# A change to a kernel

A Trainium2 kernel in Tile. Each change is traced through the code before it is run; then its result is given, and at the end why.

## The inputs

From the reference program:

~~~python
kernel_name = 'mk_sandwich_d1_jaxref_r4_b7be8c'
~~~

The reference program's inputs, by name, type and shape:

~~~text
L0_attn_x: float32 [2, 4096, 256]
L0_attn_W_in: float32 [1024, 256]
L0_attn_W_x: float32 [34, 512]
L0_attn_W_dt: float32 [512, 1]
L0_attn_b_dt: float32 [512]
L0_attn_A_log: float32 [512, 16]
L0_attn_B_bias: float32 [16]
L0_attn_C_bias: float32 [16]
L0_attn_B_norm_w: float32 [16]
L0_attn_C_norm_w: float32 [16]
L0_attn_rope_freqs: float32 [8]
L0_attn_D: float32 [512]
L0_attn_W_out: float32 [256, 512]
L0_ffn_ln1_g: float32 [256]
L0_ffn_ln1_b: float32 [256]
L0_ffn_w1: float32 [1024, 256]
L0_ffn_b1: float32 [1024]
L0_ffn_ln2_g: float32 [1024]
L0_ffn_ln2_b: float32 [1024]
L0_ffn_w2: float32 [256, 1024]
L0_ffn_b2: float32 [256]
~~~

## The kernel

This version passes the check below. Parts that the changes do not touch are left out, as marked.

~~~python
from contextlib import ExitStack
import concourse.bass as bass
import concourse.tile as tile
from concourse import mybir
from concourse.masks import make_identity
from concourse._compat import with_exitstack
F32 = mybir.dt.float32
AF = mybir.ActivationFunctionType
ALU = mybir.AluOpType
AX = mybir.AxisListType
PSUM = bass.MemoryType.PSUM
P = 128
G = 32
T = 512
NC4 = T // P
DM = 256
DI = 512
NJ = DI // P
NS = 16
NG = P // G
NQ = NS // NG
HID = 1024
NH = HID // P
LN_EPS = 1e-5
# ... lines 25 to 32 left out
def mamba_ffn_kernel(
    ctx: ExitStack,
    tc: tile.TileContext,
    x: bass.AP,
    w_inT: bass.AP,
    w_xT: bass.AP,
    w_dt: bass.AP,
    b_dt: bass.AP,
    a_log: bass.AP,
    b_bias: bass.AP,
    c_bias: bass.AP,
    b_norm: bass.AP,
    c_norm: bass.AP,
    rope_freqs: bass.AP,
    d_skip: bass.AP,
    w_outT: bass.AP,
    ln1_g: bass.AP,
    ln1_b: bass.AP,
    w1T: bass.AP,
    b1: bass.AP,
    ln2_g: bass.AP,
    ln2_b: bass.AP,
    w2T: bass.AP,
    b2: bass.AP,
    out: bass.AP,
):
    nc = tc.nc
    B, L, _ = x.shape
    NBLK = L // T
    NB = B * NBLK
    const = ctx.enter_context(tc.tile_pool(name="const", bufs=1))
    small = ctx.enter_context(tc.tile_pool(name="small", bufs=2))
    p1 = ctx.enter_context(tc.tile_pool(name="p1", bufs=1))
    scan = ctx.enter_context(tc.tile_pool(name="scan", bufs=2))
    ps_da = ctx.enter_context(tc.tile_pool(name="ps_da", bufs=4, space=PSUM))
    ps_y = ctx.enter_context(tc.tile_pool(name="ps_y", bufs=1, space=PSUM))
    ps_mm = ctx.enter_context(tc.tile_pool(name="ps_mm", bufs=2, space=PSUM))
    ps_ff = ctx.enter_context(tc.tile_pool(name="ps_ff", bufs=1, space=PSUM))
    ctx.enter_context(tc.manual_schedule())
    special = nc.scalar.activation
    def mm_tile(shape, name):
        return ps_mm.tile(shape, F32, tag="mm", name=name)
    def tokens(ap, k):
# ... lines 76 to 85 stand in the diff
    nc.vector.tensor_scalar_mul(nident, ident, -1.0)
    fold = const.tile([P, G], F32, name="fold")
    nc.vector.tensor_add(fold, ident[:, 0:G], ident[:, G : 2 * G])
    nc.vector.tensor_add(fold, fold, ident[:, 2 * G : 3 * G])
# ... lines 90 to 101 stand in the diff
    nc.scalar.dma_start(wx, w_xT.rearrange("(j p) s -> p j s", p=P))
    wo = const.tile([P, NJ, DM], F32, name="wo")
    nc.gpsimd.dma_start(wo, w_outT.rearrange("(j p) m -> p j m", p=P))
    def column(src, n, name):
# ... lines 106 to 114 stand in the diff
    g2 = column(ln2_g, NH, "g2")
    lb2 = column(ln2_b, NH, "lb2")
    b1c = column(b1, NH, "b1c")
    bcbias = const.tile([P, 2, NS], F32, name="bcbias")
    nc.gpsimd.dma_start(bcbias[:, 0, :], b_bias.partition_broadcast(P))
    nc.gpsimd.dma_start(bcbias[:, 1, :], c_bias.partition_broadcast(P))
    bcnorm = const.tile([P, 2, NS], F32, name="bcnorm")
    nc.gpsimd.dma_start(bcnorm[:, 0, :], b_norm.partition_broadcast(P))
    nc.gpsimd.dma_start(bcnorm[:, 1, :], c_norm.partition_broadcast(P))
    b2bc = const.tile([P, DM], F32, name="b2bc")
    nc.gpsimd.dma_start(b2bc, b2.partition_broadcast(P))
    aneg = const.tile([P, NJ, NQ, NG], F32, name="aneg")
    for n in range(NG):
        for j in range(NJ):
            nc.sync.dma_start(
                aneg[n * G : (n + 1) * G, j],
                bass.AP(
                    tensor=a_log.tensor,
                    offset=a_log.offset + j * P * NS + n,
                    ap=[[NS, G], [NG, NQ], [G * NS, NG], [1, 1]],
                ),
            )
    freqs = const.tile([P, NS // 2], F32, name="freqs")
    nc.gpsimd.dma_start(freqs, rope_freqs.partition_broadcast(P))
    def decay_rates():
        special(aneg, aneg, AF.Exp)
        nc.vector.tensor_scalar(aneg, aneg, -1.0, -A_FLOOR, ALU.mult, ALU.min)
    def centre_out():
        wom = small.tile([P, NJ], F32, tag="rows", name="wom")
        nc.vector.tensor_reduce(wom, wo, AX.X, ALU.add)
        nc.vector.tensor_scalar_mul(wom, wom, 1.0 / DM)
        for j in range(NJ):
            nc.vector.tensor_scalar_sub(wo[:, j, :], wo[:, j, :], wom[:, j : j + 1])
    w1q = const.tile([P, 2, HID], F32, name="w1q")
    w2q = const.tile([P, NH, DM + 1], F32, name="w2q")
    def ternary(src, wide, nk, width):
# ... lines 151 to 153 left out
        def load():
            nc.sync.dma_start(
                w.rearrange("p (k n) -> p k n", k=nk), src.rearrange("(k p) n -> p k n", p=P)
            )
        def magnitude():
            rows = small.tile([P, 1], F32, tag="rows", name="rows")
            nc.scalar.activation(q, w, AF.Abs, accum_out=rows)
            t["rows"] = rows
        def total():
            tot = mm_tile([P, 1], "tot")
            nc.tensor.matmul(tot, lhsT=ones, rhs=t["rows"], start=True, stop=True)
            t["tot"] = tot
        def scales():
            mean = small.tile([P, 1], F32, tag="mean", name="mean")
            nc.vector.tensor_scalar(mean, t["tot"], 1.0 / (DM * HID), 1e-5, ALU.mult, ALU.max)
            t["scale"] = small.tile([P, 1], F32, tag="scale", name="scale")
            nc.vector.reciprocal(t["scale"], mean)
            t["inv"] = small.tile([P, 1], F32, tag="inv", name="inv")
            nc.vector.reciprocal(t["inv"], t["scale"])
        def round_():
            nc.vector.tensor_scalar(q, w, t["scale"], ROUND, ALU.mult, ALU.add)
            nc.vector.tensor_scalar(q, q, ROUND, -1.0, ALU.subtract, ALU.max)
        def clip():
            nc.vector.tensor_scalar(q, q, 1.0, t["inv"], ALU.min, ALU.mult)
# ... lines 178 to 181 left out
        return w.rearrange("p (k n) -> p k n", k=nk), [
            load, magnitude, total, scales, round_, clip, apart, together,
        ]
    def weights_1(wide):
        w, steps = ternary(w1T, wide, 2, HID)
        t = {}
        def offsets():
            t["pb"] = mm_tile([P, NH], "pb1")
            for f in range(NH):
# ... lines 191 to 203 left out
    def weights_2(wide):
        w, steps = ternary(w2T, wide, NH, DM)
        t = {}
        def offsets():
            t["pb"] = mm_tile([P, DM], "pb2")
            for f in range(NH):
                nc.tensor.matmul(
                    t["pb"],
                    lhsT=lb2[:, f : f + 1].to_broadcast([P, P]),
                    rhs=w[:, f, :],
                    start=(f == 0),
                    stop=(f == NH - 1),
                )
        def gains():
            nc.vector.tensor_add(b2bc, t["pb"], b2bc)
            for f in range(NH):
                nc.vector.tensor_scalar_mul(w[:, f, :], w[:, f, :], g2[:, f : f + 1])
        def hidden_mean():
            t["pm"] = mm_tile([P, DM], "pm")
            for f in range(NH):
                nc.tensor.matmul(
                    t["pm"], lhsT=ones, rhs=w[:, f, :], start=(f == 0), stop=(f == NH - 1)
                )
        def centre():
            m = p1.tile([P, DM], F32, tag="junk", name="m2")
            nc.vector.tensor_scalar_mul(m, t["pm"], 1.0 / HID)
            nc.vector.tensor_sub(w, w, m[:, None, :].to_broadcast([P, NH, DM]))
        def output_mean():
            wm = small.tile([P, NH + 1], F32, tag="wm", name="wm", bufs=1)
            nc.vector.tensor_reduce(wm[:, 0:NH], w, AX.X, ALU.add)
            nc.vector.tensor_reduce(wm[:, NH : NH + 1], b2bc, AX.X, ALU.add)
            nc.vector.tensor_scalar_mul(wm, wm, 1.0 / DM)
            t["wm"] = wm
        def finish():
            wm = t["wm"]
            for f in range(NH):
                nc.vector.tensor_scalar_sub(w2q[:, f, 0:DM], w[:, f, :], wm[:, f : f + 1])
            nc.vector.tensor_scalar_sub(b2bc, b2bc, wm[:, NH : NH + 1])
# ... lines 242 to 248 stand in the diff
            self.src, self.scale, self.eps, self.name = src, scale, eps, name
            self.mv = small.tile([P, NC4, 2], F32, tag="mv", name=f"mv_{name}")
            self.st = small.tile([P, NC4, 6], F32, tag="st", name=f"st_{name}")
        def stats(self, cs):
            for c in cs:
# ... lines 254 to 266 stand in the diff
                nc.scalar.activation(
                    self.o[:, c, :],
                    self.src[:, c, :],
                    AF.Identity,
                    bias=self.nm[:, c : c + 1],
                    scale=self.rs[:, c : c + 1],
                )
        def turn(self, kk):
            if kk == 0:
                self.oT = p1.tile([P, 2, T], F32, tag="oT", name=f"oT_{self.name}")
                self.pt = {}
            self.pt[kk] = mm_tile([P, T], f"pt_{self.name}_{kk}")
            for c in range(NC4):
                nc.tensor.transpose(
                    self.pt[kk][:, c * P : (c + 1) * P],
                    self.o[:, c, kk * P : (kk + 1) * P],
                    ident,
                )
        def evict(self, kk):
            nc.scalar.copy(self.oT[:, kk, :], self.pt[kk])
    class Block:
        pass
    def new_block(k):
        s = Block()
# ... lines 291 to 299 stand in the diff
        for kk in range(2):
            nc.tensor.matmul(
                s.pz[e],
                lhsT=wi[:, kk, e * P : (e + 1) * P],
                rhs=s.na.oT[:, kk, :],
                start=(kk == 0),
                stop=(kk == 1),
            )
    def keep(s, e):
        if e == 0:
            s.xp = p1.tile([P, NJ, T], F32, tag="xp", name=f"xp_{s.k}")
            s.zs = {}
        if e >= NJ:
            s.zs[e - NJ] = p1.tile([P, T], F32, tag="zs", name=f"zs_{s.k}_{e - NJ}", bufs=8)
        nc.scalar.copy(s.xp[:, e, :] if e < NJ else s.zs[e - NJ], s.pz.pop(e))
    def silu_x(s):
        special(s.xp, s.xp, AF.Silu)
        s.xlast = small.tile([P, NJ], F32, tag="xlast", name=f"xlast_{s.k}")
        nc.scalar.copy(s.xlast, s.xp[:, :, T - 1])
    def silu_z(s, js):
        for j in js:
            special(s.zs[j], s.zs[j], AF.Silu)
    def bc_project(s, cs):
        if cs[0] == 0:
            s.pbc = ps_ff.tile([P, NC4, 2 * NS + 2], F32, tag="ff", name=f"pbc_{s.k}")
        for c in cs:
            for j in range(NJ):
                nc.tensor.matmul(
                    s.pbc[:, c, :],
                    lhsT=s.xp[:, j, c * P : (c + 1) * P],
                    rhs=wx[:, j, :],
                    start=(j == 0),
# ... lines 332 to 346 stand in the diff
        nc.vector.tensor_scalar_max(s.lam, s.pbc[:, :, 2 * NS + 1], -87.0)
        s.bc = small.tile([P, NC4, 2, NS], F32, tag="bc", name=f"bc_{k}")
        nc.vector.tensor_add(
            s.bc,
            s.pbc[:, :, 0 : 2 * NS].rearrange("p c (s n) -> p c s n", s=2),
            bcbias[:, None, :, :].to_broadcast([P, NC4, 2, NS]),
        )
    def bc_square(s):
        special(s.lam, s.lam, AF.Exp, scale=-1.0)
# ... lines 356 to 365 stand in the diff
    def bc_scale(s):
        flat = s.bc.rearrange("p c s n -> p (c s) n")
        nc.gpsimd.tensor_mul(flat, flat, s.ms[:, :, None].to_broadcast([P, NC4 * 2, NS]))
        nc.gpsimd.tensor_mul(s.bc, s.bc, bcnorm[:, None, :, :].to_broadcast([P, NC4, 2, NS]))
# ... lines 370 to 417 stand in the diff
        nc.vector.tensor_scalar_sub(tn, turns, ROUND)
        for part in (PI2_HI, PI2_MID, PI2_LO):
            nc.vector.scalar_tensor_tensor(ang, tn, -part, ang, ALU.mult, ALU.add)
        nc.vector.tensor_scalar(s.ang, ang, -3.1415925, 3.1415925, ALU.max, ALU.min)
    def sines(s):
        k = s.k
        s.sn = small.tile([P, NC4, H], F32, tag="sn", name=f"sn_{k}")
        s.cs = small.tile([P, NC4, H], F32, tag="cs", name=f"cs_{k}")
        special(s.sn, s.ang, AF.Sin)
        special(s.cs, s.ang, AF.Sin, scale=0.5)
    def rotate_a(s):
        k, sn, cs = s.k, s.sn, s.cs
        nc.gpsimd.tensor_mul(cs, cs, cs)
        nc.gpsimd.tensor_scalar(cs, cs, -2.0, 1.0, ALU.mult, ALU.add)
        pairs = s.bc.rearrange("p c s (h two) -> p c s h two", two=2)
        ve, vo = pairs[:, :, :, :, 0], pairs[:, :, :, :, 1]
        snb = sn[:, :, None, :].to_broadcast([P, NC4, 2, H])
        csb = cs[:, :, None, :].to_broadcast([P, NC4, 2, H])
        s.tt = [
            small.tile([P, NC4, 2, H], F32, tag=f"t{i}", name=f"t{i}_{k}", bufs=1)
            for i in range(4)
        ]
        nc.gpsimd.tensor_mul(s.tt[0], ve, csb)
        nc.gpsimd.tensor_mul(s.tt[1], vo, snb)
        nc.gpsimd.tensor_mul(s.tt[2], ve, snb)
# ... lines 443 to 450 stand in the diff
        nc.gpsimd.tensor_mul(s.bdotc, s.rot[:, :, 0:NS], s.rot[:, :, NS : 2 * NS])
# ... lines 452 to 499 stand in the diff
        for m in range(2):
            t = scan.tile([P, T], F32, tag="bc"[m], name=f"{'bc'[m]}_{s.k}_{q}", bufs=5)
            for n in range(NG):
                nc.sync.dma_start(
                    t[n * G : (n + 1) * G, :],
                    s.bc_d[m * NS + NG * q + n, :].partition_broadcast(G),
                )
            pair.append(t)
        s.bcq[q] = pair
    def load_last(s):
        s.blast = scan.tile([P, NQ], F32, tag="blast", name=f"blast_{s.k}")
        for n in range(NG):
            nc.sync.dma_start(
                s.blast[n * G : (n + 1) * G, :],
                bass.AP(
                    tensor=s.bc_d.tensor,
                    offset=s.bc_d.offset + n * T + T - 1,
                    ap=[[0, G], [NG * T, NQ], [1, 1]],
# ... lines 518 to 531 stand in the diff
        if s.first:
            s.ini[j] = None
            return
# ... lines 535 to 541 stand in the diff
        s.ini[j] = ini
    das, us, prs, late = {}, {}, {}, []
    def unit_da(s, j, q, c):
        da = ps_da.tile([P, T], F32, tag="da", name=f"da_{s.k}_{j}_{q}_{c}")
        special(da, s.ch[j, "dtr"][:, c, :], AF.Exp, scale=aneg[:, j, q, c : c + 1])
# ... lines 547 to 553 stand in the diff
        da, u = das.pop((s.k, j, q, c)), us.pop((s.k, j, q, c))
        ini = 0.0 if s.ini[j] is None else s.ini[j][:, q, c : c + 1]
        last = s.hl[:, j, q, c : c + 1]
        pr = scan.tile([P, T], F32, tag="pr", name=f"pr_{name}", bufs=6)
        prs[s.k, j, q, c] = pr
        if c < 2:
            nc.vector.tensor_tensor_scan(da, da, u, ini, ALU.mult, ALU.add)
            nc.vector.tensor_mul(pr, da, s.bcq[q][1])
            nc.vector.tensor_copy(last, da[:, T - 1 : T])
        else:
            g = scan.tile([P, T], F32, tag="g", name=f"g_{name}", bufs=3)
            nc.vector.tensor_tensor_scan(g, da, u, ini, ALU.mult, ALU.add)
            def product():
                nc.gpsimd.tensor_mul(pr, g, s.bcq[q][1])
                nc.scalar.copy(last, g[:, T - 1 : T])
            late.append(product)
    def sum_states(s, j, q):
        if q == 0:
            s.y = ps_y.tile([P, T], F32, tag="y", name=f"y_{s.k}_{j}")
            nc.tensor.matmul(s.y, lhsT=nident, rhs=s.dx[j], start=True, stop=False)
        for c in range(NG):
            nc.tensor.matmul(
                s.y[c * G : (c + 1) * G, :],
                lhsT=fold,
                rhs=prs.pop((s.k, j, q, c)),
                start=False,
                stop=(q == NQ - 1),
# ... lines 581 to 583 left out
    def out_project(s, h):
        s.p2[h] = mm_tile([P, 2, DM], f"po_{s.k}_{h}")
        for i in range(2):
            c = 2 * h + i
            for j in range(NJ):
                nc.tensor.matmul(
                    s.p2[h][:, i, :],
# ... lines 591 to 593 left out
                    stop=(j == NJ - 1),
                )
    def out_square(s, h):
        ss = small.tile([P, 2], F32, tag="ss", name=f"ss_{s.k}_{h}")
        for i in range(2):
            junk = p1.tile([P, DM], F32, tag="junk", name=f"junk_{s.k}_{h}_{i}")
            nc.scalar.activation(junk, s.p2[h][:, i, :], AF.Square, accum_out=ss[:, i : i + 1])
        s.ff["ss", h] = ss
    def out_power(s, h):
        s.ff["rs", h] = small.tile([P, 2], F32, tag="rso", name=f"rso_{s.k}_{h}")
        power(s.ff["rs", h], s.ff["ss", h], 1.0 / DM, LN_EPS)
    def residual(s, h):
        po, rs = s.p2.pop(h), s.ff["rs", h]
        for i in range(2):
            xc = s.x[:, 2 * h + i, :]
            nc.vector.scalar_tensor_tensor(xc, po[:, i, :], rs[:, i : i + 1], xc, ALU.mult, ALU.add)
    def ffn_1(s, f):
        s.ph[f] = mm_tile([P, T], f"ph_{s.k}_{f}")
        for kk in range(2):
            nc.tensor.matmul(
                s.ph[f],
                lhsT=w1q[:, kk, f * P : (f + 1) * P],
                rhs=s.nh.oT[:, kk, :],
# ... lines 617 to 619 left out
    def ffn_keep(s, f):
        if f == 0:
            s.h1 = p1.tile([P, NH, T], F32, tag="h1", name=f"h1_{s.k}")
        nc.scalar.activation(s.h1[:, f, :], s.ph.pop(f), AF.Identity, bias=b1c[:, f : f + 1])
    def gelu(s):
        for h in range(2):
            fs = slice(4 * h, 4 * h + 4)
            special(s.h1[:, fs, :], s.h1[:, fs, :], AF.Gelu)
    def ffn_2(s, c):
        po = ps_ff.tile([P, DM + 1 + P], F32, tag="ff", name=f"pf_{s.k}_{c}")
        for f in range(NH):
            gT = s.h1[:, f, c * P : (c + 1) * P]
            nc.tensor.matmul(
                po[:, 0 : DM + 1],
                lhsT=gT,
                rhs=w2q[:, f, :],
                start=(f == 0),
                stop=(f == NH - 1),
                skip_group_check=True,
            )
            nc.tensor.matmul(
                po[:, DM + 1 :],
                lhsT=gT,
                rhs=gT,
                start=False,
                stop=(f == NH - 1),
                skip_group_check=True,
            )
        s.ff["po"] = po
    def ffn_sums(s, c):
        k, po = s.k, s.ff["po"]
        junk = p1.tile([P, DM], F32, tag="junk", name=f"junk2_{k}_{c}")
        ss = small.tile([P, 2], F32, tag="ssf", name=f"ssf_{k}_{c}")
# ... lines 653 to 663 stand in the diff
        o = s.o2[:, c, :]
        nc.vector.scalar_tensor_tensor(
            o, s.ff["po"][:, 0:DM], s.ff["rs"], b2bc, ALU.mult, ALU.add
        )
    def ffn_square(s, c):
        s.ff["so"] = small.tile([P, 1], F32, tag="so", name=f"so_{s.k}_{c}")
        junk = p1.tile([P, DM], F32, tag="junk", name=f"junk_{s.k}_{c}")
        nc.scalar.activation(junk, s.o2[:, c, :], AF.Square, accum_out=s.ff["so"])
    def ffn_power(s, c):
        s.ff["rg"] = small.tile([P, 1], F32, tag="rsg", name=f"rsg_{s.k}_{c}")
        power(s.ff["rg"], s.ff["so"], 1.0 / DM, LN_EPS)
    def finish(s, c):
        nc.vector.scalar_tensor_tensor(
            s.x[:, c, :], s.o2[:, c, :], s.ff["rg"], s.x[:, c, :], ALU.mult, ALU.add
        )
        if c == NC4 - 1:
            nc.sync.dma_start(tokens(out, s.k), s.x)
    def plan_ahead(s, prev):
        t = []
        def at(u, f, *args):
            t.append((u, len(t), lambda: f(*args)))
        def begin():
            s.na = Norm(s.xpre, 1.0, LN_EPS, f"a{s.k}")
        at(0, begin)
# ... lines 688 to 694 stand in the diff
        at(8, lambda: s.na.turn(1))
        at(9, lambda: s.na.evict(0))
        at(10, lambda: s.na.evict(1))
        for e in range(2 * NJ):
            at(11 + e, project, s, e)
            at(12 + e, keep, s, e)
        at(17, silu_x, s)
        at(19, bc_project, s, (0, 1))
        at(20, bc_project, s, (2, 3))
# ... lines 704 to 740 stand in the diff
        return sorted(t, key=lambda p: p[:2])
    def plan_behind(s):
        t = []
        def at(u, f, *args):
            t.append((u, len(t), lambda: f(*args)))
        def begin():
            s.x = x_load(s.k, "xpost")
        def norm():
            s.nh = Norm(s.x, 1.0 + LN_EPS, LN_EPS * LN_EPS, f"h{s.k}")
        at(0, begin)
        for h in range(2):
            at(5 + 2 * h, out_project, s, h)
            at(8 + 2 * h, out_square, s, h)
            at(9 + 2 * h, out_power, s, h)
            at(11 + 2 * h, residual, s, h)
        at(12, norm)
# ... lines 757 to 763 stand in the diff
        at(21, lambda: s.nh.turn(1))
# ... lines 765 to 775 stand in the diff
            at(u + 6, ffn_square, s, c)
            at(u + 7, ffn_power, s, c)
            at(u + 9, finish, s, c)
        return sorted(t, key=lambda p: p[:2])
    def plan_weights():
# ... lines 781 to 787 stand in the diff
    issued = {"da": 0, "u": 0}
    def ahead(m, what, make):
        while issued[what] < min(m, len(units)):
            k, j, q, c = units[issued[what]]
            make(blocks[k], j, q, c)
            issued[what] += 1
    def run(plans, unit):
        for plan in plans:
            while plan and plan[0][0] <= unit:
                plan.pop(0)[2]()
    blocks = {0: new_block(0)}
# ... lines 799 to 805 stand in the diff
        if k + 1 < NB:
            nxt = blocks[k + 1] = new_block(k + 1)
            nxt.xpre = xnext
            plans.append(plan_ahead(nxt, cur))
        plans.append(plan_behind(prev) if prev is not None else plan_weights())
        for m in range(NU):
            j, q, c = m // (NQ * NG), m // NG % NQ, m % NG
            if q == 0 and c == 0:
                if j == 0:
                    initial(cur, prev, 0)
                if j < NJ - 1:
                    load_ch(cur, j + 1, "dtr")
                    load_ch(cur, j + 1, "vr")
            if q == NQ - 1 and c == 0 and j < NJ - 1:
                initial(cur, prev, j + 1)
            base = k * NU + m
            ahead(base + 4, "da", unit_da)
            ahead(base + 5, "u", unit_u)
            for f in late:
                f()
            late.clear()
            unit_scan(cur, j, q, c)
            if c == 2 and base > NG:
                kk, jj, qq, _ = units[base - 2 - NG]
                sum_states(blocks[kk], jj, qq)
            if c == 0 and base > 2 * NG:
                kk, jj, qq, _ = units[base - 2 * NG]
# ... lines 833 to 840 stand in the diff
        f()
    sum_states(cur, NJ - 1, NQ - 1)
    gate(cur, NJ - 1)
    run([plan_behind(cur)], 2 * NU)
_INS = [
    ("L0_attn_x", False),
    ("L0_attn_W_in", True),
    ("L0_attn_W_x", True),
    ("L0_attn_W_dt", False),
    ("L0_attn_b_dt", False),
    ("L0_attn_A_log", False),
    ("L0_attn_B_bias", False),
    ("L0_attn_C_bias", False),
    ("L0_attn_B_norm_w", False),
    ("L0_attn_C_norm_w", False),
    ("L0_attn_rope_freqs", False),
    ("L0_attn_D", False),
    ("L0_attn_W_out", True),
    ("L0_ffn_ln1_g", False),
    ("L0_ffn_ln1_b", False),
    ("L0_ffn_w1", True),
    ("L0_ffn_b1", False),
    ("L0_ffn_ln2_g", False),
# ... lines 864 to 867 left out
def kernel(**inputs):
# ... lines 869 to 875 left out
    for name, turned in _INS:
        a = _np.asarray(inputs[name])
        a = _np.ascontiguousarray(a.T if turned else a)
        arrays[f"in_{name}_dram"] = a
        args.append(nc.dram_tensor(f"in_{name}_dram", a.shape, _mybir.dt.from_np(a.dtype), kind="ExternalInput").ap())
    shape = arrays["in_L0_attn_x_dram"].shape
    args.append(nc.dram_tensor("out_0_dram", shape, F32, kind="ExternalOutput").ap())
# ... lines 883 to 886 left out
~~~

## The check

Each version is built for the chip and then run in the instruction-level simulator with its race detector on. The run must end, and the outputs must be finite and agree with the reference within bounds. A version can fail by a data race, a semaphore race, a deadlock, NaN or inf, wrong values, a read of memory that it has not written, or a refusal by the build. The simulator fills memory that was never written with NaN and refuses most reads of bytes that still belong to an earlier tile. Tile gives a tile its slot at its first write; tiles of one tag take their slots in the order in which the code first writes them, while other ready work may be reordered; a deadlock over slots is found when the kernel is built.

## Change 1, to the kernel above

~~~diff
--- before.py
+++ after.py
@@ -76,10 +76,14 @@
         b, t0 = k // NBLK, (k % NBLK) * T
         return ap[b, t0 : t0 + T, :].rearrange("(c p) d -> p c d", p=P)
     def x_load(k, tag):
-        xt = p1.tile([P, NC4, DM], F32, tag=tag, name=f"{tag}_{k}")
+        if tag == "h1":
+            xt = p1.tile([P, NH, T], F32, tag="h1", name=f"xpre_{k}")
+            xt = xt[:, 0:2, :].rearrange("p a (b d) -> p (a b) d", d=DM)
+        else:
+            xt = p1.tile([P, NC4, DM], F32, tag=tag, name=f"{tag}_{k}")
         nc.sync.dma_start(xt, tokens(x, k))
         return xt
-    xpre0 = x_load(0, "xpre")
+    xpre0 = x_load(0, "h1")
     ident = const.tile([P, P], F32, name="ident")
     make_identity(nc, ident)
     nident = const.tile([P, P], F32, name="nident")
@@ -90,12 +94,40 @@
     nc.vector.tensor_add(fold, fold, ident[:, 3 * G : 4 * G])
     ones = const.tile([P, P], F32, name="ones")
     nc.gpsimd.memset(ones, 1.0)
-    meancol = const.tile([P, 1], F32, name="meancol")
-    nc.gpsimd.memset(meancol, 1.0 / DI)
     mhalf = const.tile([P, 8], F32, name="mhalf")
     nc.gpsimd.memset(mhalf, -0.5)
-    rtmp = const.tile([P, 2, T + 1], F32, name="rtmp")
-    nc.gpsimd.memset(rtmp, 0.0)
+    zcol = const.tile([P, 1], F32, name="zcol")
+    nc.gpsimd.memset(zcol, 0.0)
+    def ones_where(name, base):
+        t = const.tile([P, P], F32, name=name)
+        nc.gpsimd.memset(t, 0.0)
+        nc.gpsimd.affine_select(
+            out=t,
+            in_=t,
+            compare_op=ALU.not_equal,
+            fill=1.0,
+            base=base,
+            pattern=[[-1, P]],
+            channel_multiplier=1,
+        )
+        return t
+    shift = ones_where("shift", 1)
+    wrap = ones_where("wrap", 1 - P)
+    upto = const.tile([P, P], F32, name="upto")
+    nc.gpsimd.affine_select(
+        out=upto,
+        in_=ones,
+        compare_op=ALU.is_ge,
+        fill=0.0,
+        base=0,
+        pattern=[[1, P]],
+        channel_multiplier=-1,
+    )
+    dtrow = const.tile([2, T], F32, name="dtrow")
+    nc.gpsimd.memset(dtrow, 1.0)
+    wbdt = const.tile([2, DI], F32, name="wbdt")
+    nc.sync.dma_start(wbdt[0:1, :], w_dt.rearrange("d o -> o d"))
+    nc.sync.dma_start(wbdt[1:2, :], b_dt[None, :])
     wi = const.tile([P, 2, 2 * DI], F32, name="wi")
     nc.sync.dma_start(wi, w_inT.rearrange("(k p) e -> p k e", p=P))
     wx = const.tile([P, NJ, 2 * NS + 2], F32, name="wx")
@@ -106,9 +138,6 @@
         t = const.tile([P, n], F32, name=name)
         nc.scalar.dma_start(t, src.rearrange("(j p) -> p j", p=P))
         return t
-    wdt = const.tile([P, NJ], F32, name="wdt")
-    nc.scalar.dma_start(wdt, w_dt.rearrange("(j p) o -> p (j o)", p=P))
-    bdt = column(b_dt, NJ, "bdt")
     dsk = column(d_skip, NJ, "dsk")
     g1 = column(ln1_g, 2, "g1")
     lb1 = column(ln1_b, 2, "lb1")
@@ -242,7 +271,7 @@
             nc.vector.memset(w2q[:, :, DM : DM + 1], 1.0)
         return steps + [offsets, gains, hidden_mean, centre, output_mean, finish]
     def power(dst, src, scale, eps):
-        nc.vector.tensor_scalar(dst, src, scale, eps, ALU.mult, ALU.add)
+        nc.gpsimd.tensor_scalar(dst, src, scale, eps, ALU.mult, ALU.add)
         nc.gpsimd.tensor_tensor(dst, dst, mhalf[:, : dst.shape[1]], ALU.pow)
     class Norm:
         def __init__(self, src, scale, eps, name):
@@ -254,13 +283,11 @@
                 nc.vector.bn_stats(self.st[:, c, :], self.src[:, c, :])
                 nc.vector.bn_aggr(self.mv[:, c, :], self.st[:, c, :])
         def power(self):
+            self.nm = small.tile([P, NC4], F32, tag="nm", name=f"nm_{self.name}")
+            nc.gpsimd.tensor_scalar(self.nm, self.mv[:, :, 0], -1.0, None, ALU.mult)
             self.rs = small.tile([P, NC4], F32, tag="rs", name=f"rs_{self.name}")
             power(self.rs, self.mv[:, :, 1], self.scale, self.eps)
-        def shift(self):
-            self.nm = small.tile([P, NC4], F32, tag="nm", name=f"nm_{self.name}")
-            nc.vector.scalar_tensor_tensor(
-                self.nm, self.mv[:, :, 0], -1.0, self.rs, ALU.mult, ALU.mult
-            )
+            nc.gpsimd.tensor_mul(self.nm, self.nm, self.rs)
             self.o = p1.tile([P, NC4, DM], F32, tag="o", name=f"o_{self.name}")
         def apply(self, cs):
             for c in cs:
@@ -291,9 +318,10 @@
         s.k, s.first = k, k % NBLK == 0
         s.bc_d = tc.dram_tile([2 * NS, T], F32, name=f"bc_d_{k}")
         s.dt_d = tc.dram_tile([DI, T], F32, name=f"dt_d_{k}")
-        s.v_d = tc.dram_tile([DI, T + 1], F32, name=f"v_d_{k}")
-        s.pz, s.dt, s.dx, s.vs, s.ph, s.bcq, s.ch, s.ini = {}, {}, {}, {}, {}, {}, {}, {}
-        s.p2, s.ff = {}, {}
+        s.v_d = tc.dram_tile([DI, T], F32, name=f"v_d_{k}")
+        s.c4_d = tc.dram_tile([DI], F32, name=f"c4_d_{k}")
+        s.pz, s.dtT, s.dx, s.vs, s.ph, s.bcq, s.ch, s.ini = {}, {}, {}, {}, {}, {}, {}, {}
+        s.p2, s.ff, s.pq, s.ps = {}, {}, {}, {}
         return s
     def project(s, e):
         s.pz[e] = mm_tile([P, T], f"pz_{s.k}_{e}")
@@ -332,15 +360,23 @@
                     stop=(j == NJ - 1),
                 )
     def dt_project(s):
-        s.pdt = ps_ff.tile([P, T], F32, tag="ff", name=f"pdt_{s.k}")
+        s.pdt = ps_ff.tile([1, T], F32, tag="ff", name=f"pdt_{s.k}")
         for j in range(NJ):
             nc.tensor.matmul(
                 s.pdt,
-                lhsT=wx[:, j, 2 * NS : 2 * NS + 1].to_broadcast([P, P]),
+                lhsT=wx[:, j, 2 * NS : 2 * NS + 1],
                 rhs=s.xp[:, j, :],
                 start=(j == 0),
                 stop=(j == NJ - 1),
             )
+    def dt_row(s):
+        nc.scalar.copy(dtrow[0:1, :], s.pdt)
+    def dt_spread(s, c):
+        pool, tag = ((ps_ff, "ff"), (ps_mm, "mm"), (ps_mm, "mm"), (ps_ff, "ff"))[c]
+        s.pq[c] = pool.tile([P, DI], F32, tag=tag, name=f"pq_{s.k}_{c}")
+        nc.tensor.matmul(
+            s.pq[c], lhsT=dtrow[:, c * P : (c + 1) * P], rhs=wbdt, start=True, stop=True
+        )
     def bc_take(s):
         k = s.k
         s.lam = small.tile([P, NC4], F32, tag="lam", name=f"lam_{k}")
@@ -356,10 +392,12 @@
         s.sq = small.tile([P, NC4, 2, NS], F32, tag="sq", name=f"sq_{s.k}", bufs=1)
         nc.gpsimd.tensor_mul(s.sq, s.bc, s.bc)
     def bc_power(s):
-        nc.vector.tensor_scalar_add(s.lam, s.lam, 1.0)
+        nc.gpsimd.tensor_scalar(s.lam, s.lam, 1.0, None, ALU.add)
         nc.vector.reciprocal(s.lam, s.lam)
         if s.first:
             nc.vector.memset(s.lam[0:1, 0:1], 1.0)
+        s.rem = small.tile([P, NC4], F32, tag="rem", name=f"rem_{s.k}")
+        nc.gpsimd.tensor_scalar(s.rem, s.lam, -1.0, 1.0, ALU.mult, ALU.add)
         s.ms = small.tile([P, NC4 * 2], F32, tag="ms", name=f"ms_{s.k}")
         nc.vector.tensor_reduce(s.ms, s.sq.rearrange("p c s n -> p (c s) n"), AX.X, ALU.add)
         power(s.ms, s.ms, 1.0 / NS, RMS_EPS)
@@ -370,48 +408,50 @@
     def softplus(s):
         if s.k == 0:
             special(freqs, freqs, AF.Softplus)
-        for j in range(NJ):
-            dt = p1.tile([P, T], F32, tag="dt", name=f"dt_{s.k}_{j}", bufs=4)
-            special(dt, s.pdt, AF.Softplus, bias=bdt[:, j : j + 1], scale=wdt[:, j : j + 1])
-            nc.sync.dma_start(s.dt_d[j * P : (j + 1) * P, :], dt)
-            s.dt[j] = dt
-    def dt_mean(s):
-        s.pmean = ps_ff.tile([1, T], F32, tag="ff", name=f"pmean_{s.k}")
-        for j in range(NJ):
+            nc.vector.tensor_scalar_mul(freqs, freqs, 1.0 / DI)
+        s.msum = small.tile([P, NC4], F32, tag="msum", name=f"msum_{s.k}")
+        for c in range(NC4):
+            if c == 3:
+                dt_spread(s, c)
+            dt = p1.tile([P, DI], F32, tag="dtT", name=f"dtT_{s.k}_{c}", bufs=4)
+            special(dt, s.pq.pop(c), AF.Softplus, accum_out=s.msum[:, c : c + 1])
+            s.dtT[c] = dt
+    def dt_sum(s, prev):
+        s.pa = ps_ff.tile([P, 4, NC4, H], F32, tag="ff", name=f"pa_{s.k}")
+        acc = s.pa[:, 3, 0, 0:NC4]
+        def add(c0, lhsT, rhs, start=False, stop=False):
             nc.tensor.matmul(
-                s.pmean, lhsT=meancol, rhs=s.dt[j], start=(j == 0), stop=(j == NJ - 1)
-            )
-    def dt_sum(s, prev):
-        s.cum = small.tile([1, T], F32, tag="cum", name=f"cum_{s.k}", bufs=1)
-        nc.vector.tensor_tensor_scan(
-            s.cum,
-            ones[0:1, 0:1].to_broadcast([1, T]),
-            s.pmean,
-            0.0 if s.first else prev.total,
-            ALU.mult,
-            ALU.add,
-        )
-        s.total = small.tile([1, 1], F32, tag="total", name=f"total_{s.k}")
-        nc.vector.tensor_copy(s.total, s.cum[:, T - 1 : T])
+                acc[:, c0:], lhsT=lhsT, rhs=rhs, start=start, stop=stop, skip_group_check=True
+            )
+        add(0, upto, s.msum, start=True)
+        for c in range(NC4 - 1):
+            n = NC4 - 1 - c
+            add(c + 1, ones, s.msum[:, c : c + 1].to_broadcast([P, n]), stop=s.first and n == 1)
+        if not s.first:
+            last = ident[:, P - 1 : P].to_broadcast([P, P])
+            add(0, last, prev.cum[:, NC4 - 1 : NC4].to_broadcast([P, NC4]), stop=True)
+    def dt_turn(s, j):
+        s.pz["dt"] = mm_tile([P, T], f"pdtj_{s.k}_{j}")
+        for c in range(NC4):
+            nc.tensor.transpose(
+                s.pz["dt"][:, c * P : (c + 1) * P], s.dtT[c][:, j * P : (j + 1) * P], ident
+            )
+    def dt_keep(s, j):
+        dt = p1.tile([P, T], F32, tag="dt", name=f"dt_{s.k}_{j}", bufs=2)
+        nc.scalar.copy(dt, s.pz.pop("dt"))
+        nc.sync.dma_start(s.dt_d[j * P : (j + 1) * P, :], dt)
     H = NS // 2
-    def dt_turn(s):
-        s.pa = ps_ff.tile([P, 3, NC4, H], F32, tag="ff", name=f"pa_{s.k}")
-        for c in range(NC4):
-            nc.tensor.matmul(
-                s.pa[:, 2, c, 0:1],
-                lhsT=s.cum[0:1, c * P : (c + 1) * P],
-                rhs=ones[0:1, 0:1],
-                start=True,
-                stop=True,
-            )
     def angles(s):
         k, pa = s.k, s.pa
         ang, turns = pa[:, 0], pa[:, 1]
         tn = small.tile([P, NC4, H], F32, tag="turns", name=f"tn_{k}", bufs=1)
         s.ang = small.tile([P, NC4, H], F32, tag="ang", name=f"ang_{k}")
+        acc = pa[:, 3, 0, 0:NC4]
+        s.cum = small.tile([P, NC4], F32, tag="cum", name=f"cum_{k}")
+        nc.vector.tensor_copy(s.cum, acc)
         nc.vector.tensor_mul(
             ang,
-            pa[:, 2, :, 0:1].to_broadcast([P, NC4, H]),
+            acc[:, :, None].to_broadcast([P, NC4, H]),
             freqs[:, None, :].to_broadcast([P, NC4, H]),
         )
         nc.vector.tensor_scalar(turns, ang, INV_2PI, ROUND, ALU.mult, ALU.add)
@@ -443,8 +483,8 @@
         nc.gpsimd.tensor_mul(s.tt[3], vo, csb)
     def rotate_b(s):
         k, tt = s.k, s.tt
-        s.rot = small.tile([P, NC4, 2 * NS + 1], F32, tag="rot", name=f"rot_{k}")
-        rp = s.rot[:, :, 0 : 2 * NS].rearrange("p c (s h two) -> p c s h two", s=2, two=2)
+        s.rot = small.tile([P, NC4, 2 * NS], F32, tag="rot", name=f"rot_{k}")
+        rp = s.rot.rearrange("p c (s h two) -> p c s h two", s=2, two=2)
         nc.gpsimd.tensor_sub(rp[:, :, :, :, 0], tt[0], tt[1])
         nc.gpsimd.tensor_add(rp[:, :, :, :, 1], tt[2], tt[3])
         s.bdotc = small.tile([P, NC4, NS], F32, tag="bdotc", name=f"bdotc_{k}", bufs=1)
@@ -452,48 +492,91 @@
     def bc_turn(s):
         s.prot = mm_tile([2 * NS, T], f"prot_{s.k}")
         for c in range(NC4):
-            nc.tensor.transpose(s.prot[:, c * P : (c + 1) * P], s.rot[:, c, 0 : 2 * NS], ident)
+            nc.tensor.transpose(s.prot[:, c * P : (c + 1) * P], s.rot[:, c, :], ident)
     def bc_store(s):
-        nc.vector.tensor_reduce(s.rot[:, :, 2 * NS], s.bdotc, AX.X, ALU.add)
         bct = p1.tile([2 * NS, T], F32, tag="bct", name=f"bct_{s.k}")
         nc.scalar.copy(bct, s.prot)
         nc.sync.dma_start(s.bc_d, bct)
-    def spread_row(s, col, name):
-        row = mm_tile([P, T], name)
+    def dot_sum(s):
+        s.dot = small.tile([P, NC4], F32, tag="dot", name=f"dot_{s.k}")
+        nc.vector.tensor_reduce(s.dot, s.bdotc, AX.X, ALU.add)
+    def dot_shift(s):
+        s.pdot = mm_tile([P, NC4], f"pdot_{s.k}")
+        nc.tensor.matmul(s.pdot, lhsT=shift, rhs=s.dot, start=True, stop=False, skip_group_check=True)
+        nc.tensor.matmul(
+            s.pdot[:, 1:NC4],
+            lhsT=wrap,
+            rhs=s.dot[:, 0 : NC4 - 1],
+            start=False,
+            stop=True,
+            skip_group_check=True,
+        )
+    def dot_take(s):
+        s.remdot = small.tile([P, NC4], F32, tag="remdot", name=f"remdot_{s.k}")
+        nc.vector.tensor_mul(s.remdot, s.pdot, s.rem)
+    def diagonal(s, col, name):
+        t = p1.tile([P, NC4, P], F32, tag="dg", name=f"{name}_{s.k}", bufs=2)
+        nc.gpsimd.tensor_mul(
+            t,
+            ident[:, None, :].to_broadcast([P, NC4, P]),
+            col[:, :, None].to_broadcast([P, NC4, P]),
+        )
+        return t
+    def diag_lam(s):
+        s.dlam = diagonal(s, s.lam, "dlam")
+    def diag_rem(s):
+        s.drem = diagonal(s, s.rem, "drem")
+    def diag_dot(s):
+        s.ddot = diagonal(s, s.remdot, "ddot")
+    def turned(s, ps, j, diag, back, start):
         for c in range(NC4):
+            lo = max(0, c * P - back)
+            skip = lo - (c * P - back)
             nc.tensor.matmul(
-                row[:, c * P : (c + 1) * P],
-                lhsT=col(c).to_broadcast([P, P]),
-                rhs=ident,
+                ps[:, lo : c * P - back + P],
+                lhsT=s.dtT[c][:, j * P : (j + 1) * P],
+                rhs=diag[:, c, skip:],
+                start=start and c == 0,
+                stop=(c == NC4 - 1),
+                skip_group_check=True,
+            )
+    def weigh(s, j):
+        s.ps[j] = mm_tile([P, T], f"ps_{s.k}_{j}")
+        turned(s, s.ps[j], j, s.dlam, 0, True)
+        turned(s, s.ps[j], j, s.drem, 1, False)
+    def weigh_x(s, j):
+        v = p1.tile([P, T], F32, tag="v", name=f"v_{s.k}_{j}", bufs=2)
+        nc.vector.tensor_mul(v, s.ps.pop(j), s.xp[:, j, :])
+        nc.sync.dma_start(s.v_d[j * P : (j + 1) * P, :], v)
+    def over(s):
+        s.po4 = mm_tile([P, NJ], f"po4_{s.k}")
+        for j in range(NJ):
+            nc.tensor.matmul(
+                s.po4[:, j : j + 1],
+                lhsT=s.dtT[0][:, j * P : (j + 1) * P],
+                rhs=s.drem[:, 0, 0:1],
                 start=True,
                 stop=True,
             )
-        return row
-    def lam_row(s, h):
-        s.plam = spread_row(s, lambda c: s.lam[:, c : c + 1], f"plam_{s.k}_{h}")
-        s.scr = mm_tile([P, T], f"scr_{s.k}_{h}")
-    def dot_row(s, h):
-        s.pdot = spread_row(s, lambda c: s.rot[:, c, 2 * NS : 2 * NS + 1], f"pdot_{s.k}_{h}")
-    def weigh(s, j):
-        r = rtmp[:, j % 2, :]
-        nc.vector.tensor_mul(s.scr, s.plam, s.dt[j])
-        nc.vector.tensor_sub(r[:, 0:T], s.dt[j], s.scr)
-        v = p1.tile([P, T + 1], F32, tag="v", name=f"v_{s.k}_{j}", bufs=2)
-        nc.vector.tensor_add(v[:, 0:T], s.scr, r[:, 1 : T + 1])
-        s.vs[j] = v
-    def weigh_x(s, prev, j):
-        v = s.vs[j]
-        nc.gpsimd.tensor_mul(v[:, 0:T], v[:, 0:T], s.xp[:, j, :])
-        if s.first:
-            nc.gpsimd.memset(v[:, T : T + 1], 0.0)
-        else:
-            nc.gpsimd.tensor_mul(v[:, T : T + 1], rtmp[:, j % 2, 0:1], prev.xlast[:, j : j + 1])
-        nc.sync.dma_start(s.v_d[j * P : (j + 1) * P, :], v)
+    def over_x(s, prev):
+        c4 = small.tile([P, NJ], F32, tag="c4", name=f"c4_{s.k}")
+        nc.vector.tensor_mul(c4, s.po4, prev.xlast)
+        nc.sync.dma_start(s.c4_d.rearrange("(j p) -> p j", p=P), c4)
     def skip(s, j):
-        nc.vector.tensor_mul(s.scr, s.pdot, rtmp[:, j % 2, 1 : T + 1])
-        s.dx[j] = p1.tile([P, T], F32, tag="dx", name=f"dx_{s.k}_{j}", bufs=5)
+        s.ps[j] = mm_tile([P, T], f"pw_{s.k}_{j}")
+        turned(s, s.ps[j], j, s.ddot, 1, True)
+        nc.tensor.matmul(
+            s.ps[j][:, T - 1 : T],
+            lhsT=ident,
+            rhs=zcol,
+            start=False,
+            stop=True,
+            skip_group_check=True,
+        )
+    def skip_x(s, j):
+        s.dx[j] = p1.tile([P, T], F32, tag="dx", name=f"dx_{s.k}_{j}", bufs=4)
         nc.vector.scalar_tensor_tensor(
-            s.dx[j], s.scr, dsk[:, j : j + 1], s.xp[:, j, :], ALU.subtract, ALU.mult
+            s.dx[j], s.ps.pop(j), dsk[:, j : j + 1], s.xp[:, j, :], ALU.subtract, ALU.mult
         )
     def load_bc(s, q):
         pair = []
@@ -518,14 +601,25 @@
                 ),
             )
     def load_ch(s, j, what):
-        width, src = (T, s.dt_d) if what == "dtr" else (T + 1, s.v_d)
-        t = scan.tile([P, NG, width], F32, tag=what, name=f"{what}_{s.k}_{j}")
+        src = s.dt_d if what == "dtr" else s.v_d
+        t = scan.tile([P, NG, T], F32, tag=what, name=f"{what}_{s.k}_{j}")
         for n in range(NG):
             nc.sync.dma_start(
                 t[n * G : (n + 1) * G],
                 src[j * P : (j + 1) * P, :].rearrange("(c i) t -> i c t", i=G),
             )
         s.ch[j, what] = t
+    def load_over(s):
+        s.over = scan.tile([P, NJ, NG], F32, tag="over", name=f"over_{s.k}")
+        for n in range(NG):
+            nc.sync.dma_start(
+                s.over[n * G : (n + 1) * G],
+                bass.AP(
+                    tensor=s.c4_d.tensor,
+                    offset=s.c4_d.offset,
+                    ap=[[1, G], [P, NJ], [G, NG], [1, 1]],
+                ),
+            )
     def initial(s, prev, j):
         if j == 0:
             s.hl = scan.tile([P, NJ, NQ, NG], F32, tag="hl", name=f"hl_{s.k}")
@@ -535,7 +629,7 @@
         ini = scan.tile([P, NQ, NG], F32, tag="ini", name=f"ini_{s.k}_{j}")
         nc.gpsimd.tensor_mul(
             ini,
-            s.ch[j, "vr"][:, :, T][:, None, :].to_broadcast([P, NQ, NG]),
+            s.over[:, j][:, None, :].to_broadcast([P, NQ, NG]),
             prev.blast[:, :, None].to_broadcast([P, NQ, NG]),
         )
         nc.gpsimd.tensor_add(ini, ini, prev.hl[:, j])
@@ -547,7 +641,7 @@
         das[s.k, j, q, c] = da
     def unit_u(s, j, q, c):
         u = scan.tile([P, T], F32, tag="u", name=f"u_{s.k}_{j}_{q}_{c}", bufs=5)
-        nc.gpsimd.tensor_mul(u, s.ch[j, "vr"][:, c, 0:T], s.bcq[q][0])
+        nc.gpsimd.tensor_mul(u, s.ch[j, "vr"][:, c, :], s.bcq[q][0])
         us[s.k, j, q, c] = u
     def unit_scan(s, j, q, c):
         name = f"{s.k}_{j}_{q}_{c}"
@@ -653,11 +747,12 @@
         nc.vector.scalar_tensor_tensor(
             junk[:, 0:P], po[:, DM + 1 :], 1.0 / HID, ident, ALU.mult, ALU.mult, accum_out=ss[:, 0:1]
         )
-        m = small.tile([P, 1], F32, tag="mf", name=f"mf_{k}_{c}")
-        nc.vector.tensor_scalar_mul(m, po[:, DM : DM + 1], 1.0 / HID)
-        nc.vector.scalar_tensor_tensor(ss[:, 1:2], m, m, ss[:, 0:1], ALU.mult, ALU.subtract)
+        m = small.tile([P, 2], F32, tag="mf", name=f"mf_{k}_{c}")
+        nc.vector.tensor_scalar_mul(m[:, 0:1], po[:, DM : DM + 1], 1.0 / HID)
+        nc.gpsimd.tensor_mul(m[:, 1:2], m[:, 0:1], m[:, 0:1])
+        nc.gpsimd.tensor_sub(ss[:, 1:2], ss[:, 0:1], m[:, 1:2])
         s.ff["rs"] = small.tile([P, 1], F32, tag="rsf", name=f"rsf_{k}_{c}")
-        power(s.ff["rs"], ss[:, 1:2], -1.0, LN_EPS)
+        power(s.ff["rs"], ss[:, 1:2], 1.0, LN_EPS)
     def ffn_out(s, c):
         if c == 0:
             s.o2 = p1.tile([P, NC4, DM], F32, tag="o", name=f"o2_{s.k}")
@@ -688,7 +783,6 @@
         at(0, lambda: s.na.stats((0, 1)))
         at(1, lambda: s.na.stats((2, 3)))
         at(2, lambda: s.na.power())
-        at(4, lambda: s.na.shift())
         at(5, lambda: s.na.apply((0, 1)))
         at(6, lambda: s.na.apply((2, 3)))
         at(8, lambda: s.na.turn(0))
@@ -704,37 +798,42 @@
         at(22, bc_take, s)
         at(22, dt_project, s)
         at(23, bc_square, s)
-        at(25, bc_power, s)
+        at(24, bc_power, s)
+        at(24, dt_row, s)
+        at(25, dt_spread, s, 0)
+        at(25, dt_spread, s, 1)
+        at(26, dt_spread, s, 2)
         at(26, softplus, s)
         at(28, bc_scale, s)
-        at(30, dt_mean, s)
-        at(32, dt_sum, s, prev)
-        at(33, dt_turn, s)
-        at(34, angles, s)
-        at(40, sines, s)
-        at(40, silu_z, s, range(NJ))
-        at(41, rotate_a, s)
-        at(42, rotate_b, s)
-        at(44, bc_turn, s)
-        at(45, bc_store, s)
-        at(45, lam_row, s, 0)
-        at(46, weigh, s, 0)
-        at(47, weigh_x, s, prev, 0)
-        at(48, weigh, s, 1)
-        at(49, weigh_x, s, prev, 1)
-        at(49, dot_row, s, 0)
-        at(50, skip, s, 0)
-        at(51, skip, s, 1)
-        at(52, lam_row, s, 1)
-        at(53, weigh, s, 2)
-        at(54, weigh_x, s, prev, 2)
-        at(55, weigh, s, 3)
-        at(56, weigh_x, s, prev, 3)
-        at(56, dot_row, s, 1)
-        at(57, skip, s, 2)
-        at(59, skip, s, 3)
+        at(28, dt_sum, s, prev)
+        for j in range(NJ):
+            at(29 + j, dt_turn, s, j)
+            at(30 + j, dt_keep, s, j)
+        at(30, angles, s)
+        at(30, diag_lam, s)
+        at(32, diag_rem, s)
+        at(34, sines, s)
+        at(34, silu_z, s, range(NJ))
+        at(35, rotate_a, s)
+        at(36, rotate_b, s)
+        at(38, bc_turn, s)
+        at(38, dot_sum, s)
+        at(39, bc_store, s)
+        at(39, dot_shift, s)
+        at(40, dot_take, s)
+        for j in range(NJ):
+            at(40 + 2 * j, weigh, s, j)
+            at(42 + 2 * j, weigh_x, s, j)
+        if not s.first:
+            at(48, over, s)
+            at(49, over_x, s, prev)
+            at(52, load_over, s)
+        at(48, diag_dot, s)
+        for j in range(NJ):
+            at(50 + 2 * j, skip, s, j)
+            at(52 + 2 * j, skip_x, s, j)
         at(48, load_ch, s, 0, "dtr")
-        at(50, load_ch, s, 0, "vr")
+        at(49, load_ch, s, 0, "vr")
         for q in range(NQ):
             at(49 + 4 * q, load_bc, s, q)
         at(60, load_last, s)
@@ -757,7 +856,6 @@
         at(12, lambda: s.nh.stats((0, 1)))
         at(14, lambda: s.nh.stats((2, 3)))
         at(15, lambda: s.nh.power())
-        at(17, lambda: s.nh.shift())
         at(18, lambda: s.nh.apply((0, 1)))
         at(19, lambda: s.nh.apply((2, 3)))
         at(21, lambda: s.nh.turn(0))
@@ -765,11 +863,11 @@
         at(22, lambda: s.nh.evict(0))
         at(23, lambda: s.nh.evict(1))
         for f in range(NH):
-            at(24 + f, ffn_1, s, f)
-            at(25 + f, ffn_keep, s, f)
-        at(34, gelu, s)
+            at(27 + f, ffn_1, s, f)
+            at(28 + f, ffn_keep, s, f)
+        at(38, gelu, s)
         for c in range(NC4):
-            u = 37 + 5 * c
+            u = 40 + 5 * c
             at(u, ffn_2, s, c)
             at(u + 3, ffn_sums, s, c)
             at(u + 5, ffn_out, s, c)
@@ -781,7 +879,7 @@
         wide = p1.tile([P, NH, T], F32, tag="h1", name="wide")
         t = []
         for i, f in enumerate([centre_out] + weights_1(wide) + weights_2(wide)):
-            t.append((1 + 2 * i, i, f))
+            t.append((8 + 2 * i, i, f))
         return t
     units = [(k, j, q, c) for k in range(NB) for j in range(NJ) for q in range(NQ) for c in range(NG)]
     NU = NJ * NQ * NG
@@ -799,7 +897,7 @@
     blocks[0].xpre = xpre0
     run([plan_ahead(blocks[0], None)], NU)
     decay_rates()
-    xnext = x_load(1, "xpre")
+    xnext = x_load(1, "h1")
     for k in range(NB):
         cur, prev = blocks[k], blocks.get(k - 1)
         plans = []
@@ -833,8 +931,8 @@
                 if qq == NQ - 1:
                     gate(blocks[kk], jj)
             run(plans, m)
-            if m == 10 and k + 2 < NB:
-                xnext = x_load(k + 2, "xpre")
+            if m == 59 and k + 2 < NB:
+                xnext = x_load(k + 2, "h1")
         run(plans, 2 * NU)
         blocks.pop(k - 2, None)
     for f in late:
~~~

### Trace

1. Hunks in order.
   - `x_load`: `xpre` becomes a half view of a p1 tile of tag `h1` (one slot).
   - Constants: `meancol` and `rtmp` go; `zcol`, `shift`, `wrap`, `upto`, `dtrow`, `wbdt` come; `wdt` and `bdt` go.
   - `power` and `Norm.power`: moved to GpSimd; `nm` is formed there.
   - `new_block`: `v_d` is T wide, `c4_d` is new.
   - dt path: `pdt` [1,T], `dt_row`, `dt_spread` (tags ff, mm, mm, ff), `dtT` with 4 slots, `msum`.
   - `dt_sum`/`angles`: prefix sums in `pa[:, 3]`. `dt_turn`/`dt_keep`: tag dt with 2 slots.
   - `rot` loses a column; `dot_*`, `diagonal` (tag dg, 2 slots), `turned`, `weigh*`, `over*`, `skip*`; dx goes from 5 to 4 slots.
   - `load_ch`, `load_over`, `initial`, `unit_u`, `ffn_sums`, and the plan times, with `x_load` at m == 59.

2. Is a shared `h1` slot overwritten too early? `xpre_1` is loaded after block 0's prologue and read at units 0, 1, 5 and 6. `wide` is first written by `load`, step index 1, at unit 8+2 = 10. `weights_2` has 8+6 = 14 steps. `weights_1` has at least 9; its list's end is left out. With 10, the last step is index 24, unit 56; with 11, unit 58. Both come before `if m == 59`. For k ≥ 1, `h1_{k-1}` is written from unit 28 and last read by `ffn_2` c=3 at 40+15 = 55, again before 59. The view [P,2,512] regrouped as (a b)=4, d=256 keeps uniform strides. Closed, apart from the unseen list.

3. Tag ff, one bank. `pbc` at 19/20 is read by `bc_take` at 22, then `dt_project` at 22 (inserted later). `dt_row` at 24 reads `pdt`; `dt_spread` 0 at 25. In `softplus`, c=0 reads `pq[0]` before `if c == 3: dt_spread(s, c)`. `pa` at 28 is last used at 30. `ffn_2` starts at 40, and its `ffn_out` at u+5 precedes the next `ffn_2`. One live tile at each point.

4. Tag mm, two banks. Units 25 and 26 hold `pq[1]` and `pq[2]` until `softplus` at 26. `nh.evict(1)` is at 23 and `ffn_1` now begins at 27, so nothing else is live there. For k=0, with 10 steps in `weights_1`, `offsets` falls at unit 26, but the ahead plan runs first in `run`, so both pq tiles have been read. From 29 on: `dt_keep` j precedes `dt_turn` j+1, beside one `ffn_1`. At 38–58: `prot`, `pdot`, `ps_0`… each is consumed before the next (unit 42: `weigh_x` 0, then `weigh` 1). `over` at 48 follows `weigh_x` 3 at 48. The two `po` tiles beside `na.turn` keep their unit numbers. No cycle found.

5. `dt_spread`: lhsT is `dtrow` [2,128], rhs `wbdt` [2,512]; row 0 of `dtrow` is written by `dt_row`, row 1 by the memset, `wbdt` by two DMAs. The result is dt[t]·w[d]+b[d], [tokens, channels], one 2 KiB bank. `accum_out` sums channels, replacing the mean; `freqs` is scaled by 1/DI once, at k=0.

6. Prefix sum. `upto` keeps i−p ≥ 0, so the first matmul is inclusive over tokens of one chunk. c=0 adds its total to columns 1..3, c=1 to 2..3, c=2 to 3. For a later block `ident[:, 127]` selects `prev.cum[127, 3]`. The Trainium skill's PSUM page says the `first_mm` matmul clears the bits of the whole bank and later ones add where bits are set; only the first has `start=True`, and it writes all four columns. `cum` has two slots, and block k's copy is read by block k+1's `dt_sum` at 28, before `angles` writes the next `cum` at 30. `H` is bound before any call of `dt_sum`.

7. `turned`. Back 0: columns cP..cP+127. Back 1, c=0: lo=0, skip=1, columns 0..126 from tokens 1..127; c=1: 127..254; c=3: 383..510. Are columns accumulated on stale data? The first matmul of `weigh` starts at c=0 and clears the bank; c=1..3 find clear bits and overwrite; the `drem` pass then adds. The value is lam[t]dt[t]+rem[t+1]dt[t+1], the former `v`. `skip` leaves column 511 unwritten until `rhs=zcol`, which overwrites it with 0, as `rtmp[T]` did. The earlier `stop=True` does nothing on the chip: that page says `last_mm` has no observable effect on hardware. Holds.

8. `shift`: fill where 1+p−i = 0, so out[i]=dot[i−1]. `wrap`: p = i+127, so only out[0] takes dot[127] of the previous chunk, added to columns 1..3. `remdot[t]` = dot[t−1]·rem[t], and shifting back gives dot[t]·rem[t+1]·dt[t+1], as before. `bdotc` is written in `rotate_b`, before `dot_sum`.

9. Slots. dg: `ddot` at 48 takes `dlam`'s slot, last read by `weigh` 3 at 46; `drem` stays for `over`. dx with 4 slots: block k's dx[3] is read by `sum_states` q=0 at m=54, and `skip_x` 3 writes at 58; dx[0], read at m=6, is replaced at 52. `gate` is left out, so a further reader cannot be excluded there. `dtT` is last read at 56 and rewritten at 26 of the next trip.

10. `over`: the four one-column matmuls each clear bits but keep data, and nothing accumulates. `c4_d` is written at 49; `load_over` at 52 reads j·128+c·32+i, matching partition nG+i. First blocks neither write nor read it, since the plan calls `over`, `over_x` and `load_over` only under `if not s.first`. `v_d` and `dt_d` rows j=0 are stored at 42 and 30, before the loads at 49 and 48.

11. GpSimd operands: can PSUM slip in? `mv`, `ss`, `ms`, `so`, `lam` and `m` are all SBUF tiles; `po[:, DM]` is still read by Vector. In `ffn_sums` the variance is ss0−m² with scale 1.0, the same sign as before. Vector instructions with PSUM, such as `dot_take`, `weigh_x`, `skip_x`, `over_x` and `angles`, each take one PSUM tensor input.

12. Space, in bytes per partition, padded to 32. const 38368: w1q 8192, w2q 8224, wi 8192, wo 4096, dtrow and wbdt 4096, three new squares 1536, the remainder 4032. p1 84992: h1 16384, zs 16384, xp, dtT and dx 8192 each, dt, v, dg, o, oT and xpost 4096 each, bct 2048, junk 1024. scan 82752: b/c 20480, u 10240, pr 12288, g 6144, dtr and vr 16384 each, small ones 832. small 6464. Total 212576 against about 208 KiB, so only a few hundred remain. The skill's SBUF page gives 208 KiB as approximate. The former total is 210880, so growth is 1696. Left-out lines in `ternary` might hold a tile, so this fits only narrowly.

13. Weighing. No wrong index, stale read or slot cycle was found. The riskiest points are the margin of a few hundred bytes and the `h1` sharing; the latter closes on `if m == 59` with last uses at 55 and 56 (58 with one more step). The forecast is a pass, with a build refusal over space as the main alternative.

Verdict before the run: it passes the check (chance of passing: 75 in 100).

### Result

The version passed the check.

## Why change 1 passed

A near version deadlocked:

~~~text
DeadlockException: Deadlock detected!
Tile u_0_0_3_2_708 (needed by I-709, InstTensorTensor from kernel.py::644) is waiting for a slot of tag 'u' of pool 'scan' (bufs=5); all of that tag's slots are held by u_0_0_2_1_634, u_0_0_2_2_646, u_0_0_2_3_661, u_0_0_3_0_672, u_0_0_3_1_693.
Tile wide_539 (needed by I-621, InstDMACopy from kernel.py::184) is waiting for a slot of tag 'h1' of pool 'p1' (bufs=1); all of that tag's slots are held by xpre_1_533.
If the tiles on a line above must be live at the same time, raise bufs= for their tag or give some of them another tag.
  line 981, in kernel: with _tile.TileContext(nc) as tc:
~~~

From that version to this one:

~~~diff
--- before.py
+++ after.py
@@ -880,5 +880,5 @@
         t = []
         for i, f in enumerate([centre_out] + weights_1(wide) + weights_2(wide)):
-            t.append((1 + 2 * i, i, f))
+            t.append((8 + 2 * i, i, f))
         return t
     units = [(k, j, q, c) for k in range(NB) for j in range(NJ) for q in range(NQ) for c in range(NG)]
~~~

The riskiest point is tag `h1`, one slot in pool `p1`. Change 1 puts `xpre_1` in it, and `wide` needs the same slot. `xpre_1` is last read by `s.na.apply((2, 3))`, a ScalarE activation at unit 6. `t.append((8 + 2 * i, i, f))` puts `load` (index 1) at unit 10 and `magnitude` (index 2) at unit 12, both after that read.

With `1 + 2 * i`, `load` falls at unit 3 and `magnitude` at unit 5. `magnitude` is a ScalarE activation that reads `w`, so it waits for the load, the load waits for `xpre_1`, and the apply that frees it stands behind `magnitude` on ScalarE. That is the cycle. `tc.manual_schedule()` makes ScalarE issue its instructions in the order written.

The message names `wide_539` held out by `xpre_1_533`; the ScalarE link is read from the code. The `u` line fits: `da` unit 9 (0_0_2_1) is issued at unit 6, behind `magnitude`, so its scan never runs, and `u_0_0_2_1_634` heads the held list.

The kernel before change 1 also had `1 + 2 * i`, but `xpre` had its own tag there. The build found the deadlock, so no program reached a chip.

The trace in hindsight. The forecast was right. One detail is false: step 1 calls the new `xpre` "a half view", but `xt[:, 0:2, :]` takes 2 of the NH = 8 rows, a quarter of the tile (4096 of 16384 bytes); nothing else in the trace rests on it. Step 2 decided it: reads of `xpre_1` at units 0, 1, 5 and 6, `load` at unit 10. It did not state that `magnitude` ahead of `apply((2, 3))` on ScalarE would close a cycle, and step 13 names the late end, `if m == 59`, as the closing line.

Step 4 passes the two `po` tiles by noting that they "keep their unit numbers", without testing that `na.turn(0)` at unit 8 waits for `residual` at 11.

The sums of step 12 recount: 212576 now, 210880 before, a few hundred left. Steps 2, 9 and 12 rested partly on left-out lines (the `weights_1` list, `gate`, `ternary`). The pass settles the build's space and slot doubts here.

To carry over. When two tiles are moved onto one single-slot tag under `manual_schedule`, check that neither the first write of the later tile nor any instruction that waits on it, directly or through others, stands on its engine ahead of an access of the earlier tile or of work that such an access depends on.
